# A change to a kernel

A Trainium2 kernel in Tile. Each change is traced through the code before it is run; then its result is given, and at the end why.

## The inputs

From the reference program:

~~~python
kernel_name = 'mk_sandwich_d1_jaxref_r4_0ae248'
_drawn_inputs = setup_inputs
def setup_inputs(seed: int=0):
    np.random.seed(seed)
    _w = jnp.asarray
    def _L0_attn_setup():
        import jax, jax.numpy as jnp
        import numpy as np
        B, S, D = (4, 512, 256)
        H, K = (16, 64)
        EPS = 0.001
        key = jax.random.key(seed)
        ks = jax.random.split(key, 11)
        s = 0.02
        return {'x': jax.random.normal(ks[0], (B, S, D), jnp.float32), 'Wq': jax.random.normal(ks[1], (D, H, K), jnp.float32) * s, 'bq': jnp.zeros((H, K), jnp.float32), 'Wk': jax.random.normal(ks[2], (D, H, K), jnp.float32) * s, 'bk': jnp.zeros((H, K), jnp.float32), 'Wv': jax.random.normal(ks[3], (D, H, K), jnp.float32) * s, 'bv': jnp.zeros((H, K), jnp.float32), 'Wo': jax.random.normal(ks[4], (H, K, D), jnp.float32) * s, 'bo': jnp.zeros((D,), jnp.float32), 'gamma': jnp.ones((D,), jnp.float32), 'beta': jnp.zeros((D,), jnp.float32)}
    _L0_attn_in = _L0_attn_setup()
    def _L0_ffn_setup():
        import jax, jax.numpy as jnp
        import numpy as np
        DIM = 256
        HIDDEN = 768
        SCALE = 1.0 / 127.0
        def _dequant(w_int, dtype):
            return w_int.astype(dtype) * jnp.asarray(SCALE, dtype)
        key = jax.random.key(seed)
        k_x, k_g, k_u, k_d = jax.random.split(key, 4)
        x = jax.random.normal(k_x, (4, 512, DIM), dtype=jnp.float32)
        w_gate = jax.random.randint(k_g, (HIDDEN, DIM), -127, 128, dtype=jnp.int32)
        w_up = jax.random.randint(k_u, (HIDDEN, DIM), -127, 128, dtype=jnp.int32)
        w_down = jax.random.randint(k_d, (DIM, HIDDEN), -127, 128, dtype=jnp.int32)
        return {'x': x, 'w_gate': w_gate, 'w_up': w_up, 'w_down': w_down}
    _L0_ffn_in = _L0_ffn_setup()
    _d = {'L0_attn_x': _L0_attn_in['x'], 'L0_attn_Wq': _L0_attn_in['Wq'], 'L0_attn_bq': _L0_attn_in['bq'], 'L0_attn_Wk': _L0_attn_in['Wk'], 'L0_attn_bk': _L0_attn_in['bk'], 'L0_attn_Wv': _L0_attn_in['Wv'], 'L0_attn_bv': _L0_attn_in['bv'], 'L0_attn_Wo': _L0_attn_in['Wo'], 'L0_attn_bo': _L0_attn_in['bo'], 'L0_attn_gamma': _L0_attn_in['gamma'], 'L0_attn_beta': _L0_attn_in['beta'], 'L0_ffn_w_gate': _L0_ffn_in['w_gate'], 'L0_ffn_w_up': _L0_ffn_in['w_up'], 'L0_ffn_w_down': _L0_ffn_in['w_down']}
    _x0 = _d['L0_attn_x']
    _d['L0_attn_x'] = jax.random.normal(jax.random.fold_in(jax.random.key(seed), 1), (2, 2048, 256), dtype=_x0.dtype)
    del _x0
    return _d
def setup_inputs(seed=0):
    import zlib
    import numpy as np
    out = dict(_drawn_inputs(seed))
    spreads = {'L0_attn_bq': (0.0, 0.8),
     'L0_attn_bk': (0.0, 2.0),
     'L0_attn_bv': (0.0, 0.349),
     'L0_attn_bo': (0.0, 0.1),
     'L0_attn_gamma': (1.0, 0.2),
     'L0_attn_beta': (0.0, 0.1)}
    factors = {'L0_attn_Wq': 8.0, 'L0_attn_Wk': 8.0, 'L0_attn_Wv': 8.0}
    for name, (base, spread) in spreads.items():
        noise = np.random.default_rng([zlib.crc32(name.encode()), seed]).standard_normal(out[name].shape)
        drawn = base * np.exp(spread * noise) if base else spread * noise
        out[name] = jnp.asarray(drawn.astype(out[name].dtype))
    for name, factor in factors.items():
        out[name] = (out[name] * factor).astype(out[name].dtype)
    return out
~~~

## The kernel

This version passes the check below. Parts that the changes do not touch are left out, as marked.

~~~python
from contextlib import ExitStack
import concourse.bass as bass
import concourse.tile as tile
from concourse import mybir
from concourse.masks import make_identity
from concourse._compat import with_exitstack
F32 = mybir.dt.float32
F32R = mybir.dt.float32r
I32 = mybir.dt.int32
AF = mybir.ActivationFunctionType
ALU = mybir.AluOpType
AX = mybir.AxisListType
PSUM = bass.MemoryType.PSUM
P = 128
# ... lines 15 to 38 left out
):
    nc = tc.nc
    B, S, D = x.shape
    H, K = Wq.shape[1:]
    HID = w_gate.shape[0]
# ... lines 44 to 46 left out
    QB = 512
    NQ = S // QB
    QT = QB // P
    HC = HID // P
    TB = 512
# ... lines 52 to 55 left out
    const = ctx.enter_context(tc.tile_pool(name="const", bufs=1))
# ... lines 57 to 60 left out
    ones = const.tile([P, K], F32, name="ones")
    nc.vector.memset(ones, 1.0)
# ... lines 63 to 67 left out
    wd_dram = dram.tile([P, 2, HC, D], F32, name="wd_dram")
# ... lines 69 to 71 left out
    def f32(t):
        return t.bitcast(F32)
    def ln_stats(src_tiles, mv, t0):
        for i, s in enumerate(src_tiles):
# ... lines 76 to 107 left out
    sp = ctx.enter_context(tc.tile_pool(name="sp", bufs=2))
    hd = ctx.enter_context(tc.tile_pool(name="hd", bufs=1))
    ps_m = ctx.enter_context(tc.tile_pool(name="ps_m", bufs=2, space=PSUM))
    def bank():
        return ps_m.tile([P, 512], F32, tag="m", name="misc")
# ... lines 113 to 125 left out
    wo, accs, raws, ctxs = {}, {}, {}, {}
    def split(dst, src):
        nc.scalar.copy(dst[:, 0], src)
        nc.vector.tensor_tensor(dst[:, 1], src, f32(dst[:, 0]), ALU.subtract)
    def sum_item(u):
        ps = bank()
        a = accs.pop(u)
        for e in range(2):
            nc.tensor.matmul(
                ps[e * K : (e + 1) * K, :], ones, a[:, e, :], start=True, stop=True
# ... lines 136 to 139 left out
        cx = op.tile([P, QB], F32, tag="cx", name="cx")
        nc.vector.tensor_tensor(cx, ps, raws.pop(u), ALU.mult)
        t = op.tile([P, 2, QB], F32R, tag="cs", name="cs")
        split(t, cx)
        ctxs[u] = t
    def wo_item(u, half):
# ... lines 146 to 148 left out
        ps = bank().rearrange("p (q d) -> p q d", q=2)
        for i in range(2):
            s = slice((2 * half + i) * P, (2 * half + i + 1) * P)
            for n, (ci, wi) in enumerate(((0, 0), (0, 1), (1, 0))):
# ... lines 153 to 155 left out
        t0 = TT * c + 2 * half
        a = acc[:, t0 : t0 + 2, :]
        nc.vector.tensor_tensor(a, ps, a if p else rows(bo_bc, 2), ALU.add)
        if p == NP - 1:
            nc.sync.dma_start(
                out=attn_dram[b, c, :, 2 * half : 2 * half + 2, :],
                in_=a,
            )
        if half == 1:
            ctxs.pop(u)
    def wide(name):
        return hd.tile([P, 2, 512], F32, tag="ht", name=name)
    def head_jobs(b, j):
        c, half = j // 2, j % 2
        t0 = 2 * half
# ... lines 171 to 206 left out
        def j5():
            ps = bank()
# ... lines 209 to 223 left out
    def prep_jobs():
        jobs = []
        def piece(w, dst, o, i0):
# ... lines 227 to 230 left out
            ps = bank()
# ... lines 232 to 240 left out
        for w, dst, no, ni in (
            (w_gate, wg_dram, HC, DC),
            (w_up, wu_dram, HC, DC),
            (w_down, wd_dram, DC, HC),
# ... lines 245 to 260 left out
    last = units[-1]
    with ExitStack() as actx:
        bw = actx.enter_context(tc.tile_pool(name="bw", bufs=1))
# ... lines 264 to 267 left out
        ptp = actx.enter_context(tc.tile_pool(name="ptp", bufs=7))
# ... lines 269 to 276 left out
        wqk, wv, T1, QA, QBt, V, nm, pts, pvs, qn = ({} for _ in range(10))
        def raw_w():
            return wp.tile([P, 512], F32, tag="raw", name="raw_w", bufs=1)
        def load_wqk(b, p):
            r = raw_w().rearrange("p (i c n) -> p i c n", i=2, c=DC)
            for i, w in enumerate((Wq, Wk)):
# ... lines 283 to 323 left out
        def x_item(c, dc, t):
            ps = bank()
# ... lines 326 to 330 left out
            nc.scalar.copy(xh[:, dc, s], ps)
            nc.vector.tensor_tensor(xl[:, dc, s], ps, f32(xh[:, dc, s]), ALU.subtract)
        def proj(w, i, c):
            ps = bank()
# ... lines 335 to 343 left out
        def nat(ps, bias, q=""):
# ... lines 345 to 347 left out
            nc.vector.scalar_tensor_tensor(l, ps, bias, f32(h), ALU.add, ALU.subtract)
# ... lines 349 to 360 left out
        def q_proj(b, p, c):
            h, qn[b, p, c] = nat(proj(wqk[b, p], 0, c), bq_sb[:, p : p + 1], "q")
            a = qp.tile([P, 2, QB], F32R, tag="QA", name="QA", bufs=3)
# ... lines 364 to 366 left out
        def q_item(b, p, c):
            t = qp.tile([K + 1, 2, QB], F32R, tag="QB", name="QB")
            by_head(t[0:K], qn.pop((b, p, c)))
            QBt[b, p, c] = t
        def v_item(b, pg, vi):
# ... lines 372 to 375 left out
            ps = bank().rearrange("p (t n) -> p t n", t=2)
# ... lines 377 to 412 left out
        def m_item(u):
            n8 = sp.tile([P, 2 * QT], F32, tag="n8", name="n8")
            nc.vector.tensor_reduce(
                n8, nm.pop(u).rearrange("p e q c -> p (e q) c"), AX.X, ALU.min
            )
            for e in range(2):
                ps = bank()
# ... lines 420 to 422 left out
                nc.scalar.copy(QBt[u][K : K + 1, e, :], ps[0:1, :])
        def scores(u, kt, e):
            b, p, c = u
            if e == 0:
                pts[u, kt] = ptp.tile([P, 2, QB], F32, tag="pt", name="pt")
            pt = pts[u, kt]
            j = kt // 4
            s = slice((kt % 4) * P, (kt % 4 + 1) * P)
            ps = ps_t.tile([P, QB], F32, tag="t", name="t")
# ... lines 432 to 436 left out
            if kt == 1:
                accs[u] = sp.tile([P, 2, QB], F32, tag="acc", name="accs")
                nc.gpsimd.tensor_tensor(accs[u], pts[u, 0], pt, ALU.add)
            elif kt > 1:
                nc.gpsimd.tensor_tensor(accs[u], accs[u], pt, ALU.add)
        def pv(u, kt):
            b, p, c = u
            if kt == 0:
                pvs[u] = ps_pv.tile([P, QB], F32, tag="pv", name="pv")
            pt = pts.pop((u, kt))
# ... lines 447 to 456 left out
            if kt == NT - 1:
                raws[u] = op.tile([P, QB], F32, tag="raw", name="raw")
                nc.scalar.copy(raws[u], pvs.pop(u))
        prep = prep_jobs()
        def items(g):
# ... lines 462 to 480 left out
            if b == 0 and 2 <= g and prep:
                put(11, prep.pop(0))
# ... lines 483 to 526 left out
            if npair % 2 == 0:
# ... lines 528 to 530 left out
                for j, s in enumerate(vsteps[c]):
# ... lines 532 to 582 left out
        for g, u in enumerate(units):
            run_unit(g, u)
        for k in range(NT - GR, NT):
            pv(last, k)
    fs = ctx.enter_context(tc.tile_pool(name="fs", bufs=2))
# ... lines 588 to 594 left out
        t = fs.tile([P, 2, DC, TB], F32R, tag="xT", name="xT")
        nc.sync.dma_start(out=f32(t), in_=xT_dram[b, c])
        xTs[ch] = t
        t = fs.tile([P, TT, D], F32, tag="x1", name="x1")
        nc.sync.dma_start(out=t, in_=x1_dram[b, c])
        x1s[ch] = t
    def gate_up(ch, hc):
        xT = xTs[ch]
        gp = ps_g.tile([P, TB], F32, tag="g", name="gp")
        up = ps_g.tile([P, TB], F32, tag="u", name="up")
        for ps, w in ((gp, fwt[0]), (up, fwt[1])):
            n = 0
            for dc in range(DC):
                for wi, xi in ((0, 0), (0, 1), (1, 0)):
                    nc.tensor.matmul(
                        ps,
                        w[:, wi, dc, hc * P : (hc + 1) * P],
# ... lines 612 to 620 left out
        hf = fs.tile([P, TB], F32, tag="hf", name="hf")
        nc.vector.scalar_tensor_tensor(hf, up, WSCALE * WSCALE, gs, ALU.mult, ALU.mult)
        t = fh.tile([P, 2, TB], F32R, tag="hT", name="hT")
        nc.scalar.copy(t[:, 0], hf)
        nc.gpsimd.tensor_tensor(t[:, 1], hf, f32(t[:, 0]), ALU.subtract)
        hTs[ch, hc] = t
    def down(ch, g):
        b, c = chunks[ch]
        fp = ps_f.tile([P, 2, D], F32, tag="f", name="fp")
        for i in range(2):
            s = slice((2 * g + i) * P, (2 * g + i + 1) * P)
            n = 0
            for hc in range(HC):
                for hi, wi in ((0, 0), (0, 1), (1, 0)):
                    nc.tensor.matmul(
                        fp[:, i, :],
                        hTs[ch, hc][:, hi, s],
                        fwt[2 + hc // 2][:, wi, hc % 2, :],
                        start=n == 0,
                        stop=n == 3 * HC - 1,
# ... lines 641 to 643 left out
    def finish(ch, gs, late):
# ... lines 645 to 650 left out
        def f1():
# ... lines 652 to 654 left out
            for k, g in enumerate(gs):
# ... lines 656 to 659 left out
                eng = nc.vector if late else nc.gpsimd
                eng.tensor_tensor(o, o, x1s[ch][:, 2 * g : 2 * g + 2, :], ALU.add)
                eng = nc.sync if late else nc.gpsimd
                eng.dma_start(out=x_like(out, b, c)[:, 2 * g : 2 * g + 2, :], in_=o)
        return [f0, f1]
    rest = [lambda: sum_item(last), None, lambda: wo_item(last, 0), lambda: wo_item(last, 1)]
# ... lines 666 to 671 left out
    for ch in range(len(chunks)):
        for hc in range(HC):
            gate_up(ch, hc)
            if hc == 2 and 0 < ch < end:
                ffn_load(ch + 1)
            if rest:
                job = rest.pop(0)
                if job:
                    job()
            if ch > 0 and hc == 1:
# ... lines 682 to 684 left out
            if ch > 0 and hc == 1:
                late.pop(0)()
            if ch > 0 and hc == 3:
                late.pop(0)()
# ... lines 689 to 712 left out
):
    nc = tc.nc
    B, S, D = x.shape
    H, K = Wq.shape[1:]
    HID = w_gate.shape[0]
# ... lines 718 to 720 left out
    QB = 512
    NQ = S // QB
    QT = QB // P
    HC = HID // P
    TB = 512
# ... lines 726 to 729 left out
    const = ctx.enter_context(tc.tile_pool(name="const", bufs=1))
# ... lines 731 to 735 left out
    ones = const.tile([P, K], F32, name="ones")
    nc.vector.memset(ones, 1.0)
# ... lines 738 to 742 left out
    wd_dram = dram.tile([P, HC, D], F32, name="wd_dram")
# ... lines 744 to 748 left out
    NW = 2 * HC * DC // 2 + DC * HC // 2
# ... lines 750 to 752 left out
    def f32(t):
        return t.bitcast(F32)
    def ln_stats(src_tiles, mv, t0):
        for i, s in enumerate(src_tiles):
# ... lines 757 to 762 left out
    def rstd_steps(rs, nb, mv, n, eps, eng=None, bank=None, by=""):
        eng = eng or nc.vector
        def temp(k, name, dtype=F32):
            if bank is not None and name not in ("ng", "ny"):
                return bank[:, k * n : (k + 1) * n]
            return small["pool"].tile([P, n], dtype, tag=f"{name}{n}{by}", name=name, bufs=2)
        by = by if bank is not None else ""
        v = temp(0, "nv")
        eng.tensor_scalar(v, mv[:, :, 1], eps, None, ALU.add)
        g = temp(1, "ng", I32)
        eng.tensor_scalar(g, v.bitcast(I32), -0.5, 1597463007.0, ALU.mult, ALU.add)
        def stt(out, a, s, b, op0):
            if eng is nc.vector:
                eng.scalar_tensor_tensor(out, a, s, b, op0, ALU.mult)
            else:
                eng.tensor_scalar(a, a, s, None, op0)
                eng.tensor_tensor(out, a, b, ALU.mult)
        h = temp(2, "nh")
        eng.tensor_scalar(h, v, -0.5, None, ALU.mult)
        y = g.bitcast(F32)
        for i in range(3):
            t = temp(3, "nt")
            eng.tensor_tensor(t, h, y, ALU.mult)
            t2 = temp(4, "nu")
            eng.tensor_tensor(t2, t, y, ALU.mult)
            d = rs if i == 2 else temp(5, "ny")
            stt(d, t2, 1.5, y, ALU.add)
            y = d
            if i == 0:
                yield
        stt(nb, mv[:, :, 0], -1.0, rs, ALU.mult)
    def ln_apply(dst, src, rstd, nbias):
        nc.scalar.activation(dst, src, AF.Identity, bias=nbias, scale=rstd)
    def x_like(ap, b, c):
        return ap[b, c * TB : (c + 1) * TB, :].rearrange("(t p) d -> p t d", p=P)
    def x_chunk(b, c):
        return x_like(x, b, c)
    def rows(ap, n):
        return ap.unsqueeze(1).to_broadcast([P, n, D])
    aw = ctx.enter_context(tc.tile_pool(name="aw", bufs=1))
    kp = ctx.enter_context(tc.tile_pool(name="kp", bufs=6))
    op = ctx.enter_context(tc.tile_pool(name="op", bufs=1))
    sp = ctx.enter_context(tc.tile_pool(name="sp", bufs=2))
    hd = ctx.enter_context(tc.tile_pool(name="hd", bufs=1))
    banks = {}
    def bank():
        return banks["pool"].tile([P, 512], F32, tag="g", name="misc")
    def double():
        return banks["t"].tile([P, 2, 512], F32, tag="t", name="t")
    gamma_bc = aw.tile([P, D], F32, name="gamma_bc")
    nc.gpsimd.dma_start(out=gamma_bc, in_=gamma.partition_broadcast(P))
    beta_bc = aw.tile([P, D], F32, name="beta_bc")
    nc.gpsimd.dma_start(out=beta_bc, in_=beta.partition_broadcast(P))
    bq_sb = aw.tile([P, NP], F32, name="bq_sb")
    nc.gpsimd.dma_start(out=bq_sb, in_=bq.rearrange("(g t) k -> (t k) g", t=2))
    bk_sb = aw.tile([P, NP], F32, name="bk_sb")
    nc.gpsimd.dma_start(out=bk_sb, in_=bk.rearrange("(g t) k -> (t k) g", t=2))
    bo_bc = aw.tile([P, D], F32, name="bo_bc")
    nc.gpsimd.dma_start(out=bo_bc, in_=bo.partition_broadcast(P))
    xh = aw.tile([P, DC, S], F32R, tag="xh", name="xh")
    xl = aw.tile([P, DC, S], F32R, tag="xl", name="xl")
    acc = aw.tile([P, NT, D], F32, name="acc")
    wo, accs, pvs, raws, ctxs, sums, invs = ({} for _ in range(7))
    def split(dst, src):
        nc.scalar.copy(dst[:, 0], src)
# ... lines 828 to 837 stand in the diff
            for i in range(QT):
                nc.sync.dma_start(
                    out=few[:, e, i : i + 1],
                    in_=row[e * K : e * K + 1, i * P : (i + 1) * P].rearrange(
                        "o (q n) -> o q n", n=1
                    ),
                )
        sums[u] = few
    def first_part(u):
        r = raws[u] = op.tile([P, QB], F32, tag="rr", name="rr")
        nc.scalar.copy(r, pvs.pop(u)[:, 0, :])
# ... lines 849 to 857 stand in the diff
    def cs_item(u):
        f = op.tile([P, QB], F32, tag="cf", name="cf")
        nc.vector.tensor_tensor(f, pvs.pop(u)[:, 0, :], raws.pop(u), ALU.add)
        yield
        t = op.tile([P, 2, QB], F32R, tag="cs", name="cs", bufs=2)
        nc.scalar.copy(t[:, 0], f)
        nc.gpsimd.tensor_tensor(t[:, 1], f, f32(t[:, 0]), ALU.subtract)
        ctxs[u] = t
    def inv_item(u):
        t = op.tile([P, 2, QT], F32, tag="rc", name="rc")
        nc.vector.reciprocal(t, sums.pop(u))
        invs[u] = t
    def look(u):
        nc.gpsimd.tensor_tensor(inverse, inverse, invs[u], ALU.add)
    def wo_half(u, n, both=None):
        b, p, c = u
        t, w, inv = ctxs[u], wo[b, p], invs[u]
        ps = [both[:, e, :] if both is not None else end_bank() for e in range(2)]
        for i in range(2):
            s = slice((2 * n + i) * P, (2 * n + i + 1) * P)
            for k, (ci, wi) in enumerate(((0, 0), (0, 1), (1, 0))):
                for e in range(2):
                    nc.tensor.matmul(
                        ps[e][:, i * D : (i + 1) * D],
                        t[half(e), ci, s],
                        w[half(e), wi, :],
                        start=k == 0,
                        stop=k == 2,
                    )
        for e in range(2):
            for i in range(2):
                q = 2 * n + i
                a = acc[:, TT * c + q, :]
                nc.vector.scalar_tensor_tensor(
                    a, ps[e][:, i * D : (i + 1) * D], inv[:, e, q : q + 1], a, ALU.mult, ALU.add
                )
        if n == 1:
            ctxs.pop(u)
            if p == NP - 1 and (b == 0 or c == 0):
                nc.sync.dma_start(
                    out=attn_dram[b, c], in_=acc[:, TT * c : TT * (c + 1), :]
                )
    def head_job(b, c, eng=None):
        def norm(dst, src, eps):
            mv = st.tile([P, TT, 2], F32, tag="mvh", name="mvh")
            ln_stats([src[:, i, :] for i in range(TT)], mv, 0)
            rs = st.tile([P, TT], F32, tag="rsh", name="rsh")
            nb = st.tile([P, TT], F32, tag="nbh", name="nbh")
            ln_rstd(rs, nb, mv, TT, eps, eng)
            yield "R"
            for i in range(TT):
                ln_apply(dst[:, i, :], src[:, i, :], rs[:, i : i + 1], nb[:, i : i + 1])
        def tile(tag, name):
            return hd.tile([P, TT, D], F32, tag=tag, name=name)
        x0 = tile("hx", "hx")
        nc.sync.dma_start(out=x0, in_=x_chunk(b, c))
        y = tile("hy", "hy")
        nc.sync.dma_start(out=y, in_=attn_dram[b, c])
        yield "R"
        yield from norm(y, y, ATTN_EPS)
        nc.gpsimd.tensor_tensor(y, y, rows(gamma_bc, TT), ALU.mult)
# ... lines 919 to 928 left out
        ps = double()
# ... lines 930 to 940 left out
    def prep_jobs():
        jobs = []
        def piece(k, w, dst, o, i0):
# ... lines 944 to 947 left out
            nc.scalar.copy(f, src)
# ... lines 949 to 954 left out
            nc.scalar.copy(hi, ps[:, : 2 * P])
            nc.vector.tensor_tensor(t[:, 1, :], ps[:, : 2 * P], f32(hi), ALU.subtract)
# ... lines 957 to 963 left out
        for w, dst, no, ni in (
            (w_gate, wg_dram, HC, DC),
            (w_up, wu_dram, HC, DC),
            (w_down, wd_dram, DC, HC),
# ... lines 968 to 996 left out
    def own_job(ch):
        b, c = chunks[ch]
        y = own_y(ch)
        def norm(dst, src, eps, *then):
# ... lines 1001 to 1010 left out
            for n in range(0, TT, 2):
# ... lines 1012 to 1014 left out
                for out, t, op in then:
                    eng = nc.gpsimd
                    o = out[:, n : n + 2, :]
                    eng.tensor_tensor(o, o, t[:, n : n + 2, :], op)
# ... lines 1019 to 1034 left out
    last = units[-1]
    EV = mybir.EngineType
    def drain(job):
        for _ in job:
            pass
    with ExitStack() as actx:
        bw = actx.enter_context(tc.tile_pool(name="bw", bufs=1))
# ... lines 1042 to 1044 left out
        ptp = actx.enter_context(tc.tile_pool(name="ptp", bufs=10))
# ... lines 1046 to 1050 left out
        wqk, wv, KT, QN, shift, V, nm, pts, two = ({} for _ in range(9))
# ... lines 1052 to 1056 left out
        def load_w(i, b, p, raw=None):
# ... lines 1058 to 1064 left out
            nc.scalar.copy(t[:, 0], r)
            nc.gpsimd.tensor_tensor(t[:, 1], r, f32(t[:, 0]), ALU.subtract)
            wqk[i, b, p] = t
        def load_wv(b, pg, raw=None):
# ... lines 1069 to 1080 left out
            nc.scalar.copy(t[:, 0], r)
            nc.gpsimd.tensor_tensor(t[:, 1], r, f32(t[:, 0]), ALU.subtract)
            wv[b, pg] = t, bias
        def load_wo(b, p):
# ... lines 1085 to 1090 left out
            nc.scalar.copy(t[:, 0], r)
            nc.gpsimd.tensor_tensor(t[:, 1], r, f32(t[:, 0]), ALU.subtract)
# ... lines 1093 to 1120 left out
        def x_item(c, t):
# ... lines 1122 to 1128 left out
            nc.scalar.copy(xh[:, :, s], ps)
            nc.vector.tensor_tensor(xl[:, :, s], ps, f32(xh[:, :, s]), ALU.subtract)
# ... lines 1131 to 1142 left out
        def projs(*what):
            ps = place()
            done = []
            for k, (i, b, p, c) in enumerate(what):
# ... lines 1147 to 1154 left out
                if i == 0:
                    t = QN[b, p, c] = qp.tile([P, 2, QB], F32R, tag="QN", name="QN")
                else:
                    t = KT[b, p, c] = kp.tile([P, 2, TB], F32R, tag="T1", name="KT")
                done.append((t, ps[:, k, :], (bq_sb, bk_sb)[i][:, p : p + 1]))
            for t, o, bias in done:
                nc.scalar.activation(t[:, 0], o, AF.Identity, bias=bias)
                nc.vector.scalar_tensor_tensor(
                    t[:, 1], o, bias, f32(t[:, 0]), ALU.add, ALU.subtract
                )
        def v_tile(b, pg, vi, early=False):
            t = V[b, pg, vi] = vp.tile([P, 4, 4 * K], F32, tag="v", name="v")
            w, bias = wv[b, pg]
            ps = place().rearrange("p a (t n) -> p (a t) n", t=2)
            for j in range(4):
                s = slice((4 * vi + j) * P, (4 * vi + j + 1) * P)
                n = 0
                for dc in range(DC):
                    for xx, wi in ((xh, 0), (xh, 1), (xl, 0)):
                        nc.tensor.matmul(
                            ps[:, j, :], xx[:, dc, s], w[:, wi, dc, :],
                            start=n == 0, stop=n == 5,
                        )
                        n += 1
            bias = bias.unsqueeze(1).to_broadcast([P, 4, 4 * K])
            if early:
                nc.scalar.copy(t, ps)
                nc.gpsimd.tensor_tensor(t, t, bias, ALU.add)
            else:
                nc.vector.tensor_tensor(t, ps, bias, ALU.add)
        def max_pair(u, i):
            b, p, c = u
            if i == 0:
                nm[u] = sp.tile([P, 2, QT, 4], F32, tag="nm", name="nm")
            kc, qt = i // QT, i % QT
            s = xdouble()
            for e in range(2):
                nc.tensor.matmul(
                    s[:, e, :],
                    QN[u][half(e), 0, qt * P : (qt + 1) * P],
                    KT[b, p, kc][half(e), 0, :],
                    start=True,
                    stop=True,
                )
            nc.vector.tensor_reduce(nm[u][:, :, qt, kc : kc + 1], s, AX.X, ALU.max, negate=True)
        def shift_job(u):
            n1 = bw.tile([P, 1], F32, tag="n1", name="n1", bufs=2)
            nc.vector.tensor_reduce(
                n1, nm.pop(u).rearrange("p e q c -> p (e q c)"), AX.X, ALU.min
            )
            row = bw.tile([1, P + 2], F32, tag="row", name="row")
            nc.sync.dma_start(
                out=row[:, :P].rearrange("o (q n) -> o q n", n=1),
                in_=n1,
            )
            yield
            one = row[:, P : P + 1]
            nc.vector.tensor_reduce(one, row[:, :P], AX.X, ALU.min)
            nc.scalar.activation(
                row[:, :P],
                one.to_broadcast([1, P]),
                AF.Identity,
                bias=headroom[0:1, :],
                scale=QSCALE,
            )
            t = shift[u] = bw.tile([P, 1], F32, tag="sh", name="sh", bufs=2)
            nc.sync.dma_start(out=t, in_=row[:, :P].rearrange("o (q n) -> o q n", n=1))
        def scores(u, kt):
            b, p, c = u
            pt = pts[u, kt] = ptp.tile([P, 2, QB], F32, tag="pt", name="pt")
            k, q = KT[b, p, kt // 4], QN[u]
            s = slice((kt % 4) * P, (kt % 4 + 1) * P)
            ps = double()
            for n, (ki, qi) in enumerate(((0, 0), (0, 1), (1, 0))):
                for e in range(2):
                    h = half(e)
                    nc.tensor.matmul(
                        ps[:, e, :], k[h, ki, s], q[h, qi, :], start=n == 0, stop=n == 2
                    )
            nc.scalar.activation(pt, ps, AF.Exp, scale=QSCALE, bias=shift[u])
        def add_up(u, j):
            p4 = [pts[u, 4 * j + i] for i in range(4)]
            def add(a, b=None):
                nc.gpsimd.tensor_tensor(accs[u], accs[u] if b is None else b, a, ALU.add)
            def dma_add(t):
                nc.gpsimd.dma_start(out=two[u], in_=t, accum_op=ALU.add)
            if j == 0:
                two[u] = bw.tile([P, 2, QB], F32, tag="two", name="two", bufs=2)
                nc.sync.dma_start(out=two[u], in_=p4[0])
                accs[u] = sp.tile([P, 2, QB], F32, tag="acc", name="accs")
                add(p4[2], p4[3])
# ... lines 1246 to 1256 stand in the diff
            dma_add(p4[0])
            for a in p4[2 if j == 1 else 1 :]:
                add(a)
            if j == 3:
                add(two.pop(u))
            yield from ()
        def pv(u, kt):
            b, p, c = u
            if kt % 4 == 0:
                pvs[u] = xdouble()
            pt = pts.pop((u, kt))
            v = V[b, p // 2, kt // 4]
            for e in range(2):
                n = (p % 2) * 2 * K + e * K
                nc.tensor.matmul(
                    pvs[u][half(e), 0, :],
                    v[:, kt % 4, n : n + K],
                    pt[:, e, :],
                    start=kt % 4 == 0,
                    stop=kt % 4 == 3,
                )
        prep = prep_jobs()
        def items(g):
            b, p, c = units[g]
            at = {}
            def put(j, kind, f, *a, late=False):
                at.setdefault((j, kind), []).append((late, lambda: f(*a)))
            def now(j, f, *a):
                def job():
                    f(*a)
                    yield from ()
                put(j, "F", job)
            left = len(units) - g
            if p == 0:
                put(1, "R", next_acc, b, c)
            if b == 0 and p and (c != 2 or p == 1) and prep:
                put(1, "R", lambda: prep.pop(0), late=True)
            if b == 1 and 4 * p + c in (5, 10, 17, 22):
                put(1, "R", head_job, 0, (5, 10, 17, 22).index(4 * p + c), nc.gpsimd, late=True)
            if left == 3:
                put(3, "R", load_ffn, 0)
            if left == 2:
                put(1, "R", load_ffn, 1)
                put(3, "R", load_ffn, 2)
            if left == 1:
                put(1, "R", load_ffn, 3)
            if left == 2:
                put(3, "R", ahead, late=True)
            if b == 0 and p == 0:
                put(1, "R", x_stats_item, 1, c, late=True)
            want = [(0, *units[g + 2])] if left > 2 else []
            nb, npair = (b, p + 1) if p + 1 < NP else (b + 1, 0)
            if nb < B:
                if c == 3:
                    now(0, projs, (1, nb, npair, 2))
                want += [
                    (1, nb, npair, i)
                    for i in {1: (0,) if nb == b else (), 2: (1,) if nb == b else (0, 1), 3: (3,)}.get(c, ())
                ]
# ... lines 1316 to 1338 left out
        def begin():
# ... lines 1340 to 1352 left out
            def rstd(c, n, eng=None):
                k = slice(c * TT, (c + n) * TT)
                ln_rstd(rsx[0][:, k], nbx[0][:, k], mvx[0][:, k, :], n * TT, LN_EPS, eng)
# ... lines 1356 to 1360 left out
            drain(ws[0])
            x_norm(0, 0, xs[0])
            drain(ws[1])
# ... lines 1364 to 1379 left out
            drain(ws[2])
# ... lines 1381 to 1393 left out
            maxima(14, 16)
            job = shift_job(first)
            next(job)
            v_tile(0, 0, 2, True)
            maxima(0, 2, units[1])
            drain(job)
            v_tile(0, 0, 3, True)
            maxima(2, 4, units[1])
            drain(load_wo(0, 0))
        ahead_job = own_job(OWN)
        def ahead():
            for _ in ahead_job:
                yield "R"
        cs = []
        running = []
        def advance(kind, late=None):
            todo = [r for r in running if late is None or r[1] == late]
            left = [r for r in running if r not in todo]
            running.clear()
            running.extend(left)
            for n, after, j in sorted(todo, key=lambda x: x[1]):
                go = n in (kind, None)
                if go:
                    n = next(j, "end")
                if n != "end":
                    running.append((n, after, j))
        def run_unit(g, u):
            at = items(g)
            ahead, then = (units + [None, None])[g + 1 : g + 3]
            behind = units[g - 1] if g else None
            for j in range(4):
                for i in range(4):
                    if j < 3 and ahead:
                        max_pair(ahead, 4 * (j + 1) + i)
                    if j == 3 and then:
                        max_pair(then, i)
                    scores(u, 4 * j + i)
                if j == 2 and ahead:
                    moving = shift_job(ahead)
                    next(moving)
                if j == 3 and ahead:
                    drain(moving)
                if j == 0 and cs:
                    drain(cs.pop())
                if j == 3 and behind:
                    inv_item(behind)
                    wo_half(behind, 0, xdouble())
                    wo_half(behind, 1, double())
                adding = add_up(u, j)
                if j % 2:
                    running.extend(("R", late, f()) for late, f in at.get((j, "R"), []))
                    advance("R", False)
                running.extend(("F", late, f()) for late, f in at.get((j, "F"), []))
                if j < 3:
                    placed[0] = False
                    advance("F")
                    placed[0] = True
                next(adding, None)
                if j == 3 and behind:
# ... lines 1453 to 1458 stand in the diff
                    first_part(u)
                elif j < 3:
                    next_part(u)
                    if j == 1 and behind:
                        sum_job(behind)
                else:
# ... lines 1465 to 1472 stand in the diff
                run_unit(g, u)
            for n, late, j in running:
                if not late:
                    drain(j)
    banks.pop("t")
    ps_c = ctx.enter_context(tc.tile_pool(name="ps_c", bufs=1, space=PSUM))
    banks["chain"] = ps_c.tile([P, 512], F32, name="chain")
    fs = ctx.enter_context(tc.tile_pool(name="fs", bufs=2))
    small["pool"] = ctx.enter_context(tc.tile_pool(name="fst", bufs=2))
    fh = ctx.enter_context(tc.tile_pool(name="fh", bufs=11))
    ps_g = ctx.enter_context(tc.tile_pool(name="ps_g", bufs=2, space=PSUM))
    ps_f = ctx.enter_context(tc.tile_pool(name="ps_f", bufs=3, space=PSUM))
    banks["pool"] = ps_g
    xTs, hTs, fps = {}, {}, {}
    def x_tile(ch):
        t = fs.tile([P, 2, DC, TB], F32R, tag="xT", name="xT")
        xTs[ch] = [t[:, 0], t[:, 1]]
        return t
    def ffn_load(ch):
        if ch >= OWN:
            return
        b, c = chunks[ch]
        if ch:
            nc.sync.dma_start(out=f32(x_tile(ch)), in_=xT_dram[b, c])
        else:
            xTs[0] = [x0T[0], x0T[1]]
        t = fs.tile([P, TT, D], F32, tag="x1", name="x1")
        nc.sync.dma_start(out=t, in_=x1_dram[b, c])
        x1s[ch] = t
    def x_out(ch):
        y = own_y(ch)
        t = x_tile(ch)
        for dc in range(DC):
            ps = bank()
            for i in range(TT):
                nc.tensor.transpose(
                    ps[:, i * P : (i + 1) * P], y[:, i, dc * P : (dc + 1) * P], ident
                )
            split(t[:, :, dc, :], ps)
            yield
    def gate_up(ch, hc):
        gp = ps_g.tile([P, TB], F32, tag="g", name="gp")
        up = ps_g.tile([P, TB], F32, tag="u", name="up")
        for ps, w in ((gp, fwt[0]), (up, fwt[1])):
            n = 0
            for dc in range(DC):
                for xi in range(2):
                    nc.tensor.matmul(
                        ps,
                        w[:, dc, hc * P : (hc + 1) * P],
                        xTs[ch][xi][:, dc, :],
                        start=n == 0,
                        stop=n == 3,
                    )
                    n += 1
        sg = fs.tile([P, TB], F32, tag="sg", name="sg")
        nc.scalar.activation(sg, gp, AF.Silu, scale=WSCALE)
        hf = fs.tile([P, TB], F32, tag="hf", name="hf")
# ... lines 1531 to 1537 stand in the diff
            pool, tag = ((ps_g, "g"), (ps_g, "u"), (ps_f, "f"), (ps_f, "f"))[i]
            fps[ch, i] = pool.tile([P, TB], F32, tag=tag, name="fp")
        elif hcs[0] == 0 and i % 2 == 0:
            fps[ch, i // 2] = ps_f.tile([P, 2, D], F32, tag="f", name="fp")
        for hc in hcs:
            for n in range(2):
                nc.tensor.matmul(
                    fp_tile(ch, i),
                    hTs[ch, hc][:, n, i * P : (i + 1) * P],
                    fwt[2 + hc // 2][:, hc % 2, :],
                    start=hc == 0 and n == 0,
                    stop=hc == HC - 1 and n == 1,
                )
    def fp_tile(ch, i):
        if ch == end:
            return fps[ch, i][:, :D]
        return fps[ch, i // 2][:, i % 2, :]
    def end_stats(ch, i, mv):
        ln_stats([fp_tile(ch, i)], mv, i)
    asked, now_at = [], {"hc": 0}
    def at(hc):
        while now_at["hc"] != hc:
            yield
    def ask(mv, eps):
        r = {"mv": mv, "eps": eps}
        asked.append(r)
        return r
    def answer():
        n = TT * len(asked)
        pool, eng = small["pool"], nc.gpsimd
        assert n <= 16
        def place(name, dtype=F32):
            return pool.tile([P, 16], dtype, tag=f"{name}j", name=name, bufs=1)[:, :n]
        v, h, t, t2 = (place(name) for name in ("nv", "nh", "nt", "nu"))
        for k, r in enumerate(asked):
            eng.tensor_scalar(
                v[:, k * TT : (k + 1) * TT], r["mv"][:, :, 1], r["eps"], None, ALU.add
            )
        g = place("ng", I32)
        eng.tensor_scalar(g, v.bitcast(I32), -0.5, 1597463007.0, ALU.mult, ALU.add)
        eng.tensor_scalar(h, v, -0.5, None, ALU.mult)
        y = g.bitcast(F32)
        for i in range(3):
            eng.tensor_tensor(t, h, y, ALU.mult)
            eng.tensor_tensor(t2, t, y, ALU.mult)
            eng.tensor_scalar(t2, t2, 1.5, None, ALU.add)
            if i < 2:
                d = pool.tile([P, 16], F32, tag="nyj", name="ny")[:, :n]
            else:
                d = pool.tile([P, 16], F32, tag="rsj", name="rsj")[:, :n]
            eng.tensor_tensor(d, t2, y, ALU.mult)
            y = d
        nb = pool.tile([P, 16], F32, tag="nbj", name="nbj")[:, :n]
        for k, r in enumerate(asked):
            c = slice(k * TT, (k + 1) * TT)
            eng.tensor_scalar(v[:, c], r["mv"][:, :, 0], -1.0, None, ALU.mult)
            r["rs"], r["nb"] = y[:, c], nb[:, c]
        eng.tensor_tensor(nb, v, y, ALU.mult)
        asked.clear()
    def late_job(ch, hc):
# ... lines 1598 to 1614 left out
        yield from at(hc)
        stats(0, 0)
        for m, (dst, src, eps, then) in enumerate(norms):
            yield from at(HC - 2)
            stats(m, 2)
            r = ask(mvs[-1], eps)
            yield from at(0)
            for i in range(TT):
                ln_apply(
                    dst[:, i, :], src[:, i, :], r["rs"][:, i : i + 1], r["nb"][:, i : i + 1]
                )
                for out, t, op in then if i % 2 else ():
                    o = out[:, i - 1 : i + 1, :]
                    nc.gpsimd.tensor_tensor(o, o, t[:, i - 1 : i + 1, :], op)
                if i == hc and m < 2:
                    stats(m + 1, 0)
                yield
    def end_mv():
        return small["pool"].tile([P, TT, 2], F32, tag="mvo", name="mvo")
    def end_out(ch, i, rs, nb, eng):
        b, c = chunks[ch]
        o = fs.tile([P, 2, D], F32, tag="o", name="o")
        for k in range(2):
            s = slice(i + k, i + k + 1)
            ln_apply(o[:, k, :], fp_tile(ch, i + k), rs[:, s], nb[:, s])
        eng.tensor_tensor(o, o, x1s[ch][:, i : i + 2, :], ALU.add)
        nc.sync.dma_start(out=x_like(out, b, c)[:, i : i + 2, :], in_=o)
    def end_job(ch):
        mv, before = end_mv(), ()
        for tiles in ((0,), (1,), (2, 3), ()):
            for i in tiles:
                down(ch, i)
            for i in before:
                end_stats(ch, i, mv)
            before = tiles
            if not tiles:
                r = ask(mv, LN_EPS)
            yield
        yield from at(0)
        end_out(ch, 0, r["rs"], r["nb"], nc.gpsimd)
        yield
        end_out(ch, 2, r["rs"], r["nb"], nc.gpsimd)
    def finish(ch):
        def end(tiles, eng):
            mv = small["pool"].tile([P, TT, 2], F32, tag="mvo", name="mvo")
            n = len(tiles)
            for k, i in enumerate(tiles):
                ln_stats([fp_tile(ch, i)], mv, k)
            rs = small["pool"].tile([P, n], F32, tag=f"rse{n}", name="rse")
            nb = small["pool"].tile([P, n], F32, tag=f"nbe{n}", name="nbe")
            ln_rstd(rs, nb, mv[:, :n, :], n, LN_EPS, *chain(4), "o")
            yield
            b, c = chunks[ch]
            for k, i in enumerate(tiles):
                o = fs.tile([P, D], F32, tag="oe", name="oe")
                ln_apply(o, fp_tile(ch, i), rs[:, k : k + 1], nb[:, k : k + 1])
                eng.tensor_tensor(o, o, x1s[ch][:, i, :], ALU.add)
                nc.sync.dma_start(out=x_like(out, b, c)[:, i, :], in_=o)
        for hcs in (range(HC - 1), range(HC - 1, HC)):
            for i in range(3):
                down(ch, i, hcs)
        first = end((0, 1, 2), nc.gpsimd)
        next(first)
        down(ch, 3)
        drain(first)
# ... lines 1680 to 1691 stand in the diff
        yield
        wo_half(last, 0)
        yield
        wo_half(last, 1)
    def verdict():
        t = op.tile([P, 4], F32, tag="few", name="ok")
        nc.vector.tensor_reduce(
            t[:, 0:1], inverse.rearrange("p e q -> p (e q)"), AX.X, ALU.max
        )
        nc.vector.tensor_scalar(t[:, 0:1], t[:, 0:1], MOST, None, ALU.is_le)
        nc.vector.tensor_reduce(t[:, 1:2], wlow, AX.X, ALU.max)
        nc.vector.tensor_scalar(t[:, 1:2], t[:, 1:2], 0.0, None, ALU.is_equal)
        nc.vector.tensor_tensor(t[:, 2:3], t[:, 0:1], t[:, 1:2], ALU.mult)
        nc.sync.dma_start(out=ok_dram.rearrange("(p o) -> p o", o=1), in_=t[:, 2:3])
        row = op.tile([1, P], F32, tag="cf", name="row")
        nc.sync.dma_start(out=row, in_=ok_dram.rearrange("(o n) -> o n", o=1))
        yield
        yield
        yield
        nc.vector.tensor_reduce(t[0:1, 3:4], row, AX.X, ALU.min)
        nc.vector.tensor_copy(good, t[0:1, 3:4])
    def end_bank():
        return ps_f.tile([P, TB], F32, tag="f", name="fp")
    drain(load_ffn(4))
    slots, jobs = [], [ahead_job]
    end = len(chunks) - 1
    LATE = {2: (OWN + 1, 2), 8: (OWN + 2, 3), 14: (OWN + 3, 2)}
    with tc.manual_schedule(engines={EV.PE, EV.DVE, EV.Activation, EV.Pool}):
        ffn_load(0)
        ffn_load(1)
        for ch in range(len(chunks)):
            for hc in range(HC):
                gate_up(ch, hc)
                n = len(slots)
                if n == 0:
                    jobs.append(last_units())
                now_at["hc"] = hc
                if n == 42:
                    jobs.append(verdict())
                if n in LATE:
                    jobs.append(late_job(*LATE[n]))
                if ch > 0 and hc == 1:
                    jobs.insert(0, end_job(ch - 1))
                if hc == 2 and OWN <= ch + 1 < len(chunks):
                    jobs.insert(0, x_out(ch + 1))
                for j in list(jobs):
                    if next(j, j) is j:
                        jobs.remove(j)
                if hc == HC - 2 and asked:
                    answer()
                if hc == 2 and 0 < ch < end:
                    ffn_load(ch + 1)
                slots.append((ch, hc))
        now_at["hc"] = 0
        for j in jobs:
            drain(j)
        finish(end)
def kernel_body(tc: tile.TileContext, *args):
    nc = tc.nc
# ... lines 1751 to 1773 left out
def kernel(**inputs):
# ... lines 1775 to 1789 left out
    for i, (shape, dtype) in enumerate(_OUTS):
# ... lines 1791 to 1797 left out
~~~

## The check

Each version is built for the chip and then run in the instruction-level simulator with its race detector on. The run must end, and the outputs must be finite and agree with the reference within bounds. A version can fail by a data race, a semaphore race, a deadlock, NaN or inf, wrong values, a read of memory that it has not written, or a refusal by the build. The simulator fills memory that was never written with NaN and refuses most reads of bytes that still belong to an earlier tile. Tile gives a tile its slot at its first write; tiles of one tag take their slots in the order in which the code first writes them, while other ready work may be reordered; a deadlock over slots is found when the kernel is built.

## Change 1, to the kernel above

~~~diff
--- before.py
+++ after.py
@@ -828,10 +828,13 @@
         nc.vector.tensor_tensor(dst[:, 1], src, f32(dst[:, 0]), ALU.subtract)
     def half(e):
         return slice(e * K, (e + 1) * K)
-    def sum_up(u, ps):
-        for e in range(2):
-            nc.tensor.matmul(ps[half(e), :], ones, accs[u][:, e, :], start=True, stop=True)
-        accs.pop(u)
+    def sum_up(u, ps, more=()):
+        parts = [accs.pop(u), *more]
+        for k, a in enumerate(parts):
+            for e in range(2):
+                nc.tensor.matmul(
+                    ps[half(e), :], ones, a[:, e, :], start=k == 0, stop=k == len(parts) - 1
+                )
     def sum_rows(u, row):
         few = op.tile([P, 2, QT], F32, tag="few", name="few")
         for e in range(2):
@@ -849,9 +852,9 @@
     def next_part(u):
         r = raws[u]
         nc.vector.tensor_tensor(r, pvs.pop(u)[:, 0, :], r, ALU.add)
-    def sum_job(u):
+    def sum_job(u, more=()):
         ps = double()[:, 0, :]
-        sum_up(u, ps)
+        sum_up(u, ps, more)
         row = op.tile([P, QB], F32, tag="cf", name="sr")
         nc.scalar.copy(row, ps)
         sum_rows(u, row)
@@ -1246,11 +1249,7 @@
                 dma_add(p4[1])
                 return
             if j == 3 and u == last:
-                yield
-                t = two.pop(u)
-                for a in p4:
-                    nc.vector.tensor_tensor(t, t, a, ALU.add)
-                add(t)
+                add(two.pop(u))
                 return
             if j == 1:
                 add(p4[1])
@@ -1453,6 +1452,7 @@
                     look(behind)
                 if j % 2:
                     advance("R", True)
+                tail = [pts[u, 4 * j + i] for i in range(4)]
                 for i in range(4):
                     pv(u, 4 * j + i)
                 if j == 0:
@@ -1465,8 +1465,8 @@
                     cs.append(cs_item(u))
                     next(cs[0])
                     if u == last:
+                        sum_job(last, tail)
                         drain(cs.pop())
-                    drain(adding)
         with tc.manual_schedule(engines={EV.PE, EV.DVE, EV.Activation, EV.Pool}):
             begin()
             for g, u in enumerate(units):
@@ -1531,7 +1531,8 @@
         nc.vector.scalar_tensor_tensor(hf, up, WSCALE * WSCALE, sg, ALU.mult, ALU.mult)
         t = fh.tile([P, 2, TB], F32R, tag="hT", name="hT")
         nc.scalar.copy(t[:, 0], hf)
-        nc.gpsimd.tensor_tensor(t[:, 1], hf, f32(t[:, 0]), ALU.subtract)
+        eng = nc.vector if hc == HC - 1 else nc.gpsimd
+        eng.tensor_tensor(t[:, 1], hf, f32(t[:, 0]), ALU.subtract)
         hTs[ch, hc] = t
     def down(ch, i, hcs=range(HC)):
         if hcs[0] == 0 and ch == end:
@@ -1680,12 +1681,6 @@
         drain(end((3,), nc.vector))
     def last_units():
         yield
-        ps = bank()
-        sum_up(last, ps)
-        row = op.tile([P, QB], F32, tag="cf", name="sr")
-        nc.scalar.copy(row, ps)
-        sum_rows(last, row)
-        yield
         yield
         inv_item(last)
         look(last)
~~~

### Trace

1. The hunks in diff order.
- `sum_up(u, ps, more=())`: the matmuls run over `[accs.pop(u), *more]`, with `start`/`stop` by list position. It touches one PSUM tile, `ones`, and the accs and pt tiles.
- `sum_job(u, more=())`: passes `more` on. It touches a `double()` tile of tag "t" and op tags "cf" and "few".
- `add_up`, case `j == 3 and u == last`: four Vector adds and a `yield` go; `add(two.pop(u))` on Pool stays.
- `run_unit`: `tail = [pts[u, 4 * j + i] for i in range(4)]` before the `pv` calls.
- `run_unit`, j = 3: `sum_job(last, tail)` is put between `next(cs[0])` and `drain(cs.pop())`; `drain(adding)` goes.
- `gate_up`: the low half of hT for hc = HC-1 moves from Pool to Vector.
- `last_units`: the `bank()`, `sum_up`, "sr" copy, `sum_rows` and one `yield` go.

2. `sum_up`. For an ordinary unit `more` is empty, so `len(parts)` is 1 and k = 0 gives start and stop both True, as before. For the last unit there are 5 parts: k = 0 (accs) starts, k = 1..3 are in the middle, k = 4 stops. The e loop is inner, so the groups on `ps[half(0), :]` (partitions 0-63) and `ps[half(1), :]` (64-127) are open together in one bank. Does the start of e = 1 clear the bits of e = 0? The Trainium skill's PSUM page says a first matmul clears its bank only over the 32-partition quadrants it writes. K = 64 makes these quadrants 0-1 and 2-3, which are disjoint. Each group then accumulates all five parts, and the width is 512 fp32, exactly one bank. Operands: `ones` is [128, 64] F32, and `a[:, e, :]` is [128, 512] F32 in SBUF, for a pt tile and for accs alike. The suspicion closes.

3. The sum itself. Are all 16 key tiles counted once for the last unit? At j = 0, `two` gets p4[0], accs gets p4[2] + p4[3], and `dma_add(p4[1])` adds the fourth. At j = 1, `add(p4[1])`, `dma_add(p4[0])`, then p4[2:] are added. At j = 2, `dma_add(p4[0])` and p4[1:] are added. That is 12 tiles, and `add(two.pop(u))` folds the DMA part into accs. Tiles 12..15 are `tail`. Before the change they went into `two` through four Vector adds; now they go through the matmul. The count is 16, and the values agree up to rounding.

4. `add_up` as a generator. The function still holds `yield from ()`, so `add_up(u, j)` still returns a generator. `next(adding, None)` now runs the last unit's j = 3 branch to its `return`, so `add(two.pop(u))` is issued before `sum_job`. For the other units the body also ends in that one `next`, because `yield from ()` yields nothing. Dropping `drain(adding)` loses nothing.

5. `tail`. `scores(u, 4 * j + i)` has filled `pts[u, 12..15]` earlier in the same j trip, and `pts.pop` happens only in `pv`, after the list is built. The list holds the tile objects, so popping the dictionary does not take them away. The pool `ptp` has 10 slots and no later unit asks for one, so keeping four of them through the sum blocks nobody. The reads close.

6. `sum_job(last, tail)` against its neighbours, slot by slot. The op pool is `tc.tile_pool(name="op", bufs=1)`. In `cs_item`:
`f = op.tile([P, QB], F32, tag="cf", name="cf")`
`nc.vector.tensor_tensor(f, pvs.pop(u)[:, 0, :], raws.pop(u), ALU.add)`
`yield`
then `nc.scalar.copy(t[:, 0], f)` and `nc.gpsimd.tensor_tensor(t[:, 1], f, ...)`. In `sum_job`:
`row = op.tile([P, QB], F32, tag="cf", name="sr")`
`nc.scalar.copy(row, ps)`.
Neither call overrides bufs, so "cf" has one slot for both. Can `row` be written while `f` is still to be read?

7. Running it. For an ordinary unit g, `next(cs[0])` at j = 3 writes `f`. At j = 0 of unit g+1, `drain(cs.pop())` issues both reads of `f`. At j = 1 of g+1, `sum_job(behind)` writes `row`. The sequence is write f, read f, write row: one slot is enough. In the old last unit, `drain(cs.pop())` followed `next(cs[0])` directly, and "sr" was written later in `last_units`, so that was in order too.

8. The new last unit, j = 3:
- `next(cs[0])`: Vector writes `f`, which takes the only "cf" slot; the generator stops at its `yield`.
- `sum_job(last, tail)`: ten matmuls, then Activation `nc.scalar.copy(row, ps)`, the first write of the next "cf" tile, then the DMAs that read `row`.
- `drain(cs.pop())`: Activation `nc.scalar.copy(t[:, 0], f)`, then Pool's subtract, the last reads of `f`.
The copy into `row` needs the slot of `f`. That slot is freed after every access to `f`, including `nc.scalar.copy(t[:, 0], f)`, which is written later in the code on the same engine.

9. Could Activation simply take the read of `f` first? The units run under `with tc.manual_schedule(engines={EV.PE, EV.DVE, EV.Activation, EV.Pool})`, which names Activation. By its name and argument, that keeps the written order on these engines, though its body is not printed. In that order the `row` copy stands ahead of the `f` copy and waits for it: a cycle of two instructions on one in-order queue. Even the Pool read needs `t[:, 0]` from the blocked copy. The skill's PSUM page calls the ScalarE queue strict FIFO, so the chip would not pass it either. Only a schedule free to hoist the later copy would escape.

10. The other slots there. "few" (bufs 1): the earlier tile `sums[behind]` is read by `inv_item(behind)` earlier in the same j = 3 trip, so it is released in order. "rc" is written only in `inv_item`, and `wo_half(behind, ...)` and `look(behind)` are ahead of the next one. The PSUM tag "t" tile follows the `double()` tile of `wo_half(behind, 1, ...)`, whose readers are already issued. None of these blocks.

11. `gate_up`. For hc = HC-1, Vector subtracts `f32(t[:, 0])` from `hf`, both in SBUF, into an F32R SBUF half: the same form `split` uses. `hf` precedes it on Vector, and the scalar copy reads only `hf`. It closes.

12. `last_units` now yields once, yields again, then calls `inv_item(last)`, which needs `sums[last]`; `sum_rows` inside `sum_job` sets that entry while tracing. `accs` is popped once only, because the second `sum_up` is gone. The `cx` tile `ctxs[last]` is set by the drain. It closes.

13. Weighing. Sums, bits, bounds and operands hold. One fault remains: with one "cf" slot, the first write of `row` on Activation precedes the read of `f` that would free the slot, on an engine under manual order. It does not depend on timing or data, and it comes at scheduling, before any value exists. The forecast is a deadlock over the slot, found by the build; the doubt lies only in the exact freedom `manual_schedule` leaves.

Verdict before the run: it deadlocks (chance of passing: 5 in 100).

### Result

The version deadlocked.

~~~text
DeadlockException: Deadlock detected!
Tile x1_25464 (needed by I-25465, InstDMACopy from kernel.py::1500) is waiting for a slot of tag 'x1' (without tag= or offset=, a tile's tag is its name) of pool 'fs' (bufs=2); all of that tag's slots are held by x1_25120, x1_25124.
Tile xT_25753 (needed by I-25754, InstDMACopy from kernel.py::1496) is waiting for a slot of tag 'xT' (without tag= or offset=, a tile's tag is its name) of pool 'fs' (bufs=2); all of that tag's slots are held by xT_25122, xT_25462.
Tile sr_25075 (needed by I-25076, InstTensorCopy from kernel.py::859) is waiting for a slot of tag 'cf' of pool 'op' (bufs=1); all of that tag's slots are held by cf_25062.
If the tiles on a line above must be live at the same time, raise bufs= for their tag or give some of them another tag.
  line 1788, in kernel: with _tile.TileContext(nc, schedule_with_timeline_sim=True) as tc:
~~~

## Trying a fix

Step 8 found this. In the message, sr_25075 is `row`, needed by the copy I-25076 at line 859, and cf_25062 is `f`, holding tag 'cf' of pool 'op' (bufs=1). A repair must write both reads of `f` before that copy; swapping two calls does so without SBUF.

~~~diff
--- before.py
+++ after.py
@@ -1466,6 +1466,6 @@
                     next(cs[0])
                     if u == last:
+                        drain(cs.pop())
                         sum_job(last, tail)
-                        drain(cs.pop())
         with tc.manual_schedule(engines={EV.PE, EV.DVE, EV.Activation, EV.Pool}):
             begin()
~~~

The order becomes write `f`, Activation copy of `f`, Pool subtract, then the copy into `row`, so one "cf" slot suffices. No tile or byte is added. The `row` copy now waits for the Pool subtract, which stands behind `add(two.pop(u))` and needs nothing from `row`. The 'x1' and 'xT' waits look like consequences of the stalled queue. The remaining risk is another slot fault hidden behind this one in left-out lines. Chance of passing: 88 in 100.

The patched version passed the check.

The run confirms that reading `f` before writing `row` cures the fault; it does not cover a chip, where the patched version was not run. The try's "A repair must write both reads of `f` before that copy" is too strong: giving `row` another tag whose slot is free by then, such as "rr", would also break the cycle. With the swap the `row` copy still waits for Pool's subtract, a wait that a separate slot would not need; the last unit's sum stays in `run_unit`.

## Why change 1 failed

The deciding rule is that a tile's slot is freed only after the tile's last access, so with one slot for the tag, on an engine that keeps its written order, a read of the old tile has to be written before the next tile's first write. It comes from the check's slot rules and the code. Before the change, the last unit's sum was written in `last_units`, after the drain had issued both reads of `f`.

On a chip. The build stops while the instructions are being ordered, so no program exists and nothing reaches a chip.

The trace in hindsight. The forecast was right. Step 8 decided it, with step 7 showing why ordinary units survive.

Step 12 misnames one tile: `ctxs[last]` has the tag and name "cs" in this kernel, not `cx`, which changes nothing in its conclusion.

Step 9 rested on a reading of `manual_schedule`, whose body is not printed; the deadlock, and the pass of the patched version with only two calls swapped, agree with it. Step 10's order on PSUM tag "t" partly rests on left-out lines, since `advance("R", False)` and `advance("R", True)` both run between `wo_half` and `sum_job`, and the jobs they step are not all printed. The message lists no wait on "t".

To carry over. When a call is moved between the two halves of a generator that holds a tile across its `yield`, check whether it first-writes a tile of the same one-slot tag on an engine whose written order is kept and which must still read the held tile, or must still do work that another engine's read of it waits for. With more slots, count the tiles of the tag that are still to be read.
